# A change to a kernel

A Trainium2 kernel in Tile for eight cores. Each change is traced through the code before it is run; then its result is given, and at the end why.

## The reference

~~~python
import numpy as np
import jax
import jax.numpy as jnp
def _softmax(x, axis=-1):
    return jax.nn.softmax(x, axis=axis)
def _gelu(x):
    return jax.nn.gelu(x, approximate=True)
def _silu(x):
    return jax.nn.silu(x)
def _sigmoid(x):
    return jax.nn.sigmoid(x)
def _layernorm(x, axis=-1, eps=1e-05):
    m = jnp.mean(x, axis=axis, keepdims=True)
    v = jnp.var(x, axis=axis, keepdims=True)
    return (x - m) / jnp.sqrt(v + eps)
def _scatter_add(tgt, idx, src, axis=0):
    return tgt.at[idx].add(src)
def _segment_sum(src, seg, n):
    return jax.ops.segment_sum(src, seg, n)
kernel_name = 'mk_cond_resid_d2_seqx_r2_b13ec0'
def setup_float32(seed: int=0):
    np.random.seed(seed)
    _w = jnp.asarray
    def _rec_inputs():
        import jax
        import jax.numpy as jnp
        _rk = jax.random.key(0)
        x = -7.109e-05 + 0.9999 * jax.random.normal(jax.random.fold_in(_rk, 1), (8, 1024, 512), jnp.float32)
        _lenS = 1024 - jax.random.randint(jax.random.fold_in(_rk, 7), (8,), 0, max(1, 1024 // 4) + 1, jnp.int32)
        _lenS2 = 1024 - jax.random.randint(jax.random.fold_in(_rk, 8), (8,), 0, max(1, 1024 // 4) + 1, jnp.int32)
        cond_512 = 0.0061147 + 1.02565 * jax.random.normal(jax.random.fold_in(_rk, 11), (8, 256), jnp.float32)
        return (x, cond_512)
    x, cond_512 = _rec_inputs()
    def _L0_cond_setup():
        import jax, jax.numpy as jnp
        import numpy as np
        W_DIM = 256
        CLAMP = 256.0
        key = jax.random.key(0)
        ks = jax.random.split(key, 6)
        B, L, C = (8, 4096, 512)
        return {'x': jax.random.normal(ks[0], (B, L, C), dtype=jnp.float32), 'w': jax.random.normal(ks[1], (B, W_DIM), dtype=jnp.float32), 'weight': jax.random.normal(ks[2], (C, C), dtype=jnp.float32), 'bias': jax.random.normal(ks[3], (C,), dtype=jnp.float32), 'affine_w': jax.random.normal(ks[4], (C, W_DIM), dtype=jnp.float32), 'affine_b': jnp.ones((C,), dtype=jnp.float32)}
    _L0_cond_all = _L0_cond_setup()
    _L0_cond_in = {k: v for k, v in _L0_cond_all.items() if k in ('weight', 'bias', 'affine_w', 'affine_b')}
    del _L0_cond_all
    def _L1_cond_setup():
        import jax, jax.numpy as jnp
        import numpy as np
        import math
        HEAD_NUM = 16
        EPS = 1e-08
        def modulated_linear(x, s, aff_w, aff_b, w, b):
            style = s @ aff_w.T + aff_b
            w_mod = w[None, :, :] * style[:, None, :]
            demod = jax.lax.rsqrt(jnp.sum(w_mod * w_mod, axis=2) + EPS)
            w_mod = w_mod * demod[:, :, None]
            return jnp.einsum('bni,boi->bno', x, w_mod) + b
        key = jax.random.key(0)
        ks = jax.random.split(key, 6)
        B, N, F, S = (8, 512, 512, 256)
        return {'x': jax.random.normal(ks[0], (B, N, F), dtype=jnp.float32), 's': jax.random.normal(ks[1], (B, S), dtype=jnp.float32), 'k_aff_w': jax.random.normal(ks[2], (F, S), dtype=jnp.float32) * 0.02, 'k_aff_b': jnp.ones((F,), dtype=jnp.float32), 'k_w': jax.random.normal(ks[3], (F, F), dtype=jnp.float32) * 0.02, 'k_b': jnp.zeros((F,), dtype=jnp.float32), 'o_aff_w': jax.random.normal(ks[4], (F, S), dtype=jnp.float32) * 0.02, 'o_aff_b': jnp.ones((F,), dtype=jnp.float32), 'o_w': jax.random.normal(ks[5], (F, F), dtype=jnp.float32) * 0.02, 'o_b': jnp.zeros((F,), dtype=jnp.float32)}
    _L1_cond_all = _L1_cond_setup()
    _L1_cond_in = {k: v for k, v in _L1_cond_all.items() if k in ('k_aff_w', 'k_aff_b', 'k_w', 'k_b', 'o_aff_w', 'o_aff_b', 'o_w', 'o_b')}
    del _L1_cond_all
    return {'x': x, 'cond_512': cond_512, 'L0_cond_weight': _L0_cond_in['weight'], 'L0_cond_bias': _L0_cond_in['bias'], 'L0_cond_affine_w': _L0_cond_in['affine_w'], 'L0_cond_affine_b': _L0_cond_in['affine_b'], 'L1_cond_k_aff_w': _L1_cond_in['k_aff_w'], 'L1_cond_k_aff_b': _L1_cond_in['k_aff_b'], 'L1_cond_k_w': _L1_cond_in['k_w'], 'L1_cond_k_b': _L1_cond_in['k_b'], 'L1_cond_o_aff_w': _L1_cond_in['o_aff_w'], 'L1_cond_o_aff_b': _L1_cond_in['o_aff_b'], 'L1_cond_o_w': _L1_cond_in['o_w'], 'L1_cond_o_b': _L1_cond_in['o_b']}
def reference_float32(x, cond_512, L0_cond_weight, L0_cond_bias, L0_cond_affine_w, L0_cond_affine_b, L1_cond_k_aff_w, L1_cond_k_aff_b, L1_cond_k_w, L1_cond_k_b, L1_cond_o_aff_w, L1_cond_o_aff_b, L1_cond_o_w, L1_cond_o_b):
    import jax
    import jax.numpy as jnp
    def _L0_cond_ref(x, w, weight, bias, affine_w, affine_b):
        import jax, jax.numpy as jnp
        import numpy as np
        W_DIM = 256
        CLAMP = 256.0
        B, L, C = x.shape
        gain = 1.0 / np.sqrt(W_DIM).astype(np.float32)
        styles = w @ (affine_w * gain).T + affine_b
        ws = weight[None, :, :] * styles[:, None, :]
        dcoefs = jax.lax.rsqrt(jnp.sum(ws * ws, axis=2) + 1e-08)
        xm = x * styles[:, None, :]
        y = jnp.einsum('blc,oc->blo', xm, weight)
        y = y * dcoefs[:, None, :]
        y = jnp.clip(y + bias, -CLAMP, CLAMP)
        return y
    def _L1_cond_ref(x, s, k_aff_w, k_aff_b, k_w, k_b, o_aff_w, o_aff_b, o_w, o_b):
        import jax, jax.numpy as jnp
        import numpy as np
        import math
        HEAD_NUM = 16
        EPS = 1e-08
        def modulated_linear(x, s, aff_w, aff_b, w, b):
            style = s @ aff_w.T + aff_b
            w_mod = w[None, :, :] * style[:, None, :]
            demod = jax.lax.rsqrt(jnp.sum(w_mod * w_mod, axis=2) + EPS)
            w_mod = w_mod * demod[:, :, None]
            return jnp.einsum('bni,boi->bno', x, w_mod) + b
        B, N, F = x.shape
        H = HEAD_NUM
        D = F // H
        kx = modulated_linear(x, s, k_aff_w, k_aff_b, k_w, k_b)
        kx = kx.reshape(B, N, H, D)
        q = k = v = kx
        scores = jnp.einsum('bnhd,bnjd->bnhj', q, k) / math.sqrt(D)
        A = jax.nn.softmax(scores, axis=-1)
        out = jnp.einsum('bnhj,bnjd->bnhd', A, v).reshape(B, N, F)
        out = modulated_linear(out, s, o_aff_w, o_aff_b, o_w, o_b)
        return out
    x = x + _L0_cond_ref(x, cond_512, L0_cond_weight, L0_cond_bias, L0_cond_affine_w, L0_cond_affine_b)
    x = x + _L1_cond_ref(x, cond_512, L1_cond_k_aff_w, L1_cond_k_aff_b, L1_cond_k_w, L1_cond_k_b, L1_cond_o_aff_w, L1_cond_o_aff_b, L1_cond_o_w, L1_cond_o_b)
    return x
_drawn_inputs = setup_float32
def setup_float32(seed=0):
    import zlib
    import numpy as np
    out = dict(_drawn_inputs(seed))
    spreads = {'L0_cond_affine_b': (1.0, 0.2),
     'L1_cond_k_aff_b': (1.0, 0.2),
     'L1_cond_k_b': (0.0, 0.1),
     'L1_cond_o_aff_b': (1.0, 0.2),
     'L1_cond_o_b': (0.0, 0.1)}
    factors = {}
    for name, (base, spread) in spreads.items():
        noise = np.random.default_rng([zlib.crc32(name.encode()), seed]).standard_normal(out[name].shape)
        drawn = base * np.exp(spread * noise) if base else spread * noise
        out[name] = jnp.asarray(drawn.astype(out[name].dtype))
    for name, factor in factors.items():
        out[name] = (out[name] * factor).astype(out[name].dtype)
    return out
def setup_inputs():
    return {k: jnp.asarray(v).astype(jnp.bfloat16) for k, v in setup_float32(0).items()}
def reference(**inputs):
    out = reference_float32(**{k: v.astype(jnp.float32) for k, v in inputs.items()})
    return jax.tree.map(lambda v: v.astype(jnp.bfloat16), out)
~~~

## The kernel

This version passes the check below.

~~~python
import math
from contextlib import ExitStack
from concourse import mybir
from concourse.libnrt import PhysicalAddress, get_dma_mask_from_physical, logical_to_physical_core_id
from concourse.masks import make_identity
F32 = mybir.dt.float32
BF16 = mybir.dt.bfloat16
ACT = mybir.ActivationFunctionType
ALU = mybir.AluOpType
AX = mybir.AxisListType.X
P = 128
B, L, C, H, D = 8, 1024, 512, 16, 32
CT = C // P
CH = 256
NCH = L // CH
NB = 32
ALL = ("core_a", "core_b", "hbm")
SCALE = 1.0 / math.sqrt(D)
BIG = 30000.0
def input_shard_spec():
    return {"x": (ALL, None, None), "cond_512": (ALL, None)}
def kernel(tc, ins, outs):
    nc = tc.nc
    out = outs[0]
    x, cond = ins["x"], ins["cond_512"]
    Ws = [ins["L0_cond_weight"], ins["L1_cond_k_w"], ins["L1_cond_o_w"]]
    As = [ins["L0_cond_affine_w"], ins["L1_cond_k_aff_w"], ins["L1_cond_o_aff_w"]]
    vecs = [ins["L0_cond_affine_b"], ins["L0_cond_bias"], ins["L1_cond_k_aff_b"], ins["L1_cond_o_aff_b"]]
    k_b, o_b = ins["L1_cond_k_b"], ins["L1_cond_o_b"]
    with ExitStack() as st:
        const = st.enter_context(tc.tile_pool(name="const", bufs=1))
        work = st.enter_context(tc.tile_pool(name="work", bufs=2))
        rcv = st.enter_context(tc.tile_pool(name="rcv", bufs=1))
        psT = st.enter_context(tc.psum_pool(name="psT", bufs=2))
        psS = st.enter_context(tc.psum_pool(name="psS", bufs=2))
        psO = st.enter_context(tc.psum_pool(name="psO", bufs=1))
        oall = [const.tile([P, 4, CH], BF16, name=f"oall{n}") for n in range(NCH)]
        with tc.manual_schedule():
            body(tc, nc, const, work, psT, psS, psO, oall, x, cond, Ws, As, vecs, k_b, o_b)
        ev = [rcv.tile([P, B, 4, CH], BF16, name=f"ev{n}") for n in range(NCH)]
        pid = nc.sync.partition_id()
        with tc.collective(replica_groups=[list(range(8))], shared_outs=[e[:] for e in ev], sems=NCH) as cc:
            for arm in tc.SwitchCoreId([mybir.EngineType.Pool]):
                rank = arm.logical % 8
                first = arm.logical - rank
                phys = [logical_to_physical_core_id(first + r, arm.node_id_4, trn_type="TRN2") for r in range(8)]
                pa = PhysicalAddress.from_phys(phys[0])
                masks = [get_dma_mask_from_physical(ps, phys[0]) for ps in phys]
                total = sum(bin(m).count("1") for m in masks)
                for n in range(NCH):
                    cc.remote_dma(ev[n][:, rank], oall[n][:], remote_sem=cc.sems[n], pid=pa.pnc,
                                  routing_id=pa.rid, dma_engine_mask=masks[rank])
                if rank == 0:
                    for n in range(NCH):
                        cc.wait_inc(cc.sems[n], total, acquire=[ev[n][:]])
            with tc.If(pid == 0):
                for n in range(NCH):
                    for c in range(4):
                        for g in range(2):
                            t0 = CH * n + 64 * c
                            nc.sync.dma_start(
                                out=out[:, t0:t0 + 64, 256 * g:256 * g + 256].rearrange("b t o -> t b o"),
                                in_=ev[n][64 * g:64 * g + 64, :, c, :])
def body(tc, nc, const, work, psT, psS, psO, oall, x, cond, Ws, As, vecs, k_b, o_b):
    def tile(shape, dt, name):
        return const.tile(shape, dt, name=name)
    aff = [tile([P, CT, 256], BF16, f"aff{i}") for i in range(3)]
    Wn = [tile([P, CT, C], BF16, f"Wn{i}") for i in range(3)]
    xs = tile([P, 8, C], BF16, "xs")
    wbc = tile([P, 256], BF16, "wbc")
    vrow = tile([16, P], BF16, "vrow")
    krow = tile([16, 4, D], BF16, "krow")
    orow = tile([P, C], BF16, "orow")
    ident = tile([P, P], BF16, "ident")
    ones = tile([P, P], BF16, "ones")
    def ldw(eng, i):
        eng.dma_start(out=Wn[i][:], in_=Ws[i].rearrange("(t p) s -> p t s", p=P))
    def lda(eng, i):
        eng.dma_start(out=aff[i][:], in_=As[i].rearrange("(t p) s -> p t s", p=P))
    def ldv(eng, i):
        eng.dma_start(out=vrow[4 * i:4 * i + 4, :], in_=vecs[i].rearrange("(t p) -> t p", p=P))
    def ldx(eng, n):
        eng.dma_start(out=xs[:, 2 * n:2 * n + 2, :], in_=x[0, CH * n:CH * n + CH, :].rearrange("(t p) c -> p t c", p=P))
    mhalf = tile([P, CT], F32, "mhalf")
    nc.gpsimd.memset(mhalf[:], -0.5)
    nc.vector.memset(ones[:], 1.0)
    nc.vector.memset(orow[:], 0.0)
    make_identity(nc, ident[:])
    nc.sync.dma_start(out=wbc[:], in_=cond[0:1, :].to_broadcast([P, 256]))
    lda(nc.scalar, 0)
    ldv(nc.sync, 0)
    ldw(nc.scalar, 0)
    ldx(nc.sync, 0)
    ldv(nc.sync, 1)
    ldv(nc.sync, 2)
    ldv(nc.sync, 3)
    lda(nc.sync, 1)
    ldw(nc.sync, 1)
    ldx(nc.sync, 1)
    lda(nc.sync, 2)
    ldw(nc.sync, 2)
    ldx(nc.sync, 2)
    ldx(nc.sync, 3)
    for c in range(4):
        nc.sync.dma_start(out=krow[:, c, :], in_=k_b.rearrange("(h d) -> h d", h=H))
        nc.sync.dma_start(out=orow[32 * c:32 * c + 1, :], in_=o_b.rearrange("(a c) -> a c", a=1))
    i16 = tile([P, 16], BF16, "i16")
    blk = tile([P, 8], BF16, "blk")
    mask = tile([P, 2], F32, "mask")
    B16 = tile([P, P], BF16, "B16")
    vcol = tile([P, 16], F32, "vcol")
    kb4 = tile([P, H], F32, "kb4")
    style = tile([P, 3, CT], F32, "style")
    s2 = tile([P, 3, CT], BF16, "s2")
    demod = tile([P, 3, CT], F32, "demod")
    WT = [tile([P, CT, C], BF16, f"WT{i}") for i in range(3)]
    Wo4 = tile([P, 4, CT, C], BF16, "Wo4")
    Z3 = [tile([P, NB, 3, 16], BF16, f"Z{i}") for i in range(2)]
    V = [tile([P, NB, 33], BF16, f"V{i}") for i in range(2)]
    x1T = [tile([P, CT, CH], BF16, f"x1T{n}") for n in range(NCH)]
    gains = [1.0 / 16.0, 1.0, 1.0]
    vofs = [0, 8, 12]
    def do_style(i):
        for t in range(CT):
            junk = work.tile([P, 256], BF16, name="junk")
            nc.vector.tensor_tensor_reduce(
                out=junk[:], in0=aff[i][:, t, :], in1=wbc[:], op0=ALU.mult, op1=ALU.add,
                scale=gains[i], scalar=vcol[:, vofs[i] + t:vofs[i] + t + 1], accum_out=style[:, i, t:t + 1])
        nc.vector.tensor_mul(s2[:, i, :], style[:, i, :], style[:, i, :])
    def transposes(i):
        pt = psO.tile([P, CT, 1024], BF16, name="pO")
        for ct in range(CT):
            for ot in range(CT):
                nc.tensor.transpose(pt[:, ct, ot * P:(ot + 1) * P], Wn[i][:, ot, ct * P:(ct + 1) * P], ident[:])
        return pt
    def squares(i, pt):
        sq = work.tile([P, CT, C], BF16, name="sq")
        for ct in range(CT):
            nc.scalar.activation(sq[:, ct, :], pt[:, ct, 0:512], ACT.Square)
        return sq
    def demods(i, sq):
        pd = psS.tile([P, CT], F32, name="pS")
        for ot in range(CT):
            for ct in range(CT):
                nc.tensor.matmul(pd[:, ot:ot + 1], lhsT=sq[:, ct, ot * P:(ot + 1) * P], rhs=s2[:, i, ct:ct + 1],
                                 start=ct == 0, stop=ct == CT - 1)
        tmp = work.tile([P, CT], F32, name="tmp")
        nc.vector.tensor_scalar(out=tmp[:], in0=pd[:], scalar1=1e-8, scalar2=None, op0=ALU.add)
        nc.gpsimd.tensor_tensor(out=demod[:, i, :], in0=tmp[:], in1=mhalf[:], op=ALU.pow)
    def scaled(i):
        dg = work.tile([P, CT, P], BF16, name="dg")
        for ot in range(CT):
            nc.vector.tensor_scalar(out=dg[:, ot, :], in0=ident[:], scalar1=demod[:, i, ot:ot + 1], scalar2=None,
                                    op0=ALU.mult)
        pt = psO.tile([P, CT, 512], F32, name="pO")
        for ct in range(CT):
            for ot in range(CT):
                nc.tensor.matmul(pt[:, ct, ot * P:(ot + 1) * P], lhsT=Wn[i][:, ot, ct * P:(ct + 1) * P],
                                 rhs=dg[:, ot, :], start=True, stop=True, skip_group_check=True)
            if ct % 2:
                nc.vector.tensor_scalar(out=WT[i][:, ct, :], in0=pt[:, ct, :], scalar1=style[:, i, ct:ct + 1],
                                        scalar2=None, op0=ALU.mult)
            else:
                nc.scalar.activation(WT[i][:, ct, :], pt[:, ct, :], ACT.Copy, scale=style[:, i, ct:ct + 1])
    def xpose(n):
        xT = work.tile([P, CT, CH], BF16, name="xT")
        for j in range(2):
            pt = psT.tile([P, CT, P], BF16, name="pT")
            for ct in range(CT):
                nc.tensor.transpose(pt[:, ct, :], xs[:, 2 * n + j, ct * P:(ct + 1) * P], ident[:])
            nc.scalar.copy(out=xT[:, :, j * P:(j + 1) * P], in_=pt[:])
        return xT
    def l0(n, xT):
        for o2 in range(2):
            ps = psT.tile([P, 2, CH], F32, name="pT")
            y = work.tile([P, 2, CH], BF16, name="y")
            for k in range(2):
                ot = 2 * o2 + k
                for ct in range(CT):
                    nc.tensor.matmul(ps[:, k, :], lhsT=WT[0][:, ct, ot * P:(ot + 1) * P], rhs=xT[:, ct, :],
                                     start=ct == 0, stop=ct == CT - 1)
                nc.scalar.activation(y[:, k, :], ps[:, k, :], ACT.Identity, bias=vcol[:, 4 + ot:5 + ot],
                                     scale=demod[:, 0, ot:ot + 1])
            nc.vector.tensor_scalar(out=y[:], in0=y[:], scalar1=-256.0, scalar2=256.0, op0=ALU.max, op1=ALU.min)
            nc.vector.tensor_add(x1T[n][:, 2 * o2:2 * o2 + 2, :], y[:], xT[:, 2 * o2:2 * o2 + 2, :])
    def khalf(n, hh):
        Z = Z3[n % 2]
        kp = psT.tile([P, 8, 64], F32, name="pT")
        for h8 in range(8):
            h = 8 * hh + h8
            for ct in range(CT):
                for c in range(4):
                    nc.tensor.matmul(kp[32 * c:32 * c + 32, h8, :], lhsT=WT[1][:, ct, 32 * h:32 * h + 32],
                                     rhs=x1T[n][:, ct, 64 * c:64 * c + 64],
                                     start=ct == 0, stop=ct == CT - 1, skip_group_check=True)
        hs = slice(8 * hh, 8 * hh + 8)
        for t in range(2):
            nc.vector.tensor_tensor(out=Z[:, :, 2 * t, hs].rearrange("p b h -> p h b"),
                                    in0=kp[:].rearrange("p h (b t) -> p t h b", t=2)[:, t],
                                    in1=kb4[:, hs].unsqueeze(2).to_broadcast([P, 8, NB]), op=ALU.add)
    def scores(n):
        Z = Z3[n % 2]
        ps = psS.tile([P, NB, 16], F32, name="pS")
        for b in range(NB):
            for t in range(2):
                for c in range(4):
                    s = slice(32 * c, 32 * c + 32)
                    nc.tensor.matmul(ps[s, b, :], lhsT=Z[s, b, t:t + 2, :].rearrange("p a q -> p (a q)"),
                                     rhs=Z[s, b, 2 * t, :], start=b == 0 and t == 0, stop=False, skip_group_check=True)
        nm = work.tile([P, NB], BF16, name="nm")
        nc.vector.tensor_reduce(out=nm[:], in_=ps[:], axis=AX, op=ALU.max, negate=True)
        dm = work.tile([P, NB, 16], BF16, name="dm")
        nc.vector.tensor_tensor(out=dm[:], in0=i16[:].unsqueeze(1).to_broadcast([P, NB, 16]),
                                in1=nm[:].unsqueeze(2).to_broadcast([P, NB, 16]), op=ALU.mult)
        return ps, dm
    def softmax(n, ps, dm):
        Z, Vn = Z3[n % 2], V[n % 2]
        nc.tensor.matmul(ps[:].rearrange("p b q -> p (b q)"), lhsT=B16[:], rhs=dm[:].rearrange("p b q -> p (b q)"),
                         start=False, stop=True, skip_group_check=True)
        pbd = work.tile([P, NB, 2, 16], BF16, name="pbd")
        for t in range(2):
            nc.scalar.activation(pbd[:, :, t, :], ps[:], ACT.Exp, scale=SCALE, bias=mask[:, t:t + 1])
        nc.vector.transpose(out=Vn[:, :, 0:32], in_=Z[:, :, 0:3:2, :])
        return pbd
    def attn(n, pbd):
        Vn = V[n % 2]
        po = psO.tile([P, 4, 512], F32, name="pO")
        for b in range(NB):
            for c in range(4):
                s = slice(32 * c, 32 * c + 32)
                nc.tensor.matmul(po[s, b // 8, 33 * (b % 8):33 * (b % 8) + 33],
                                 lhsT=pbd[s, b, :, :].rearrange("p t q -> p (t q)"), rhs=Vn[s, b, :],
                                 start=True, stop=True, skip_group_check=True)
        av = po[:, :, 0:264].rearrange("p k (b d) -> p k b d", d=33)
        rd = work.tile([P, 4, 8], F32, name="rd")
        nc.vector.reciprocal(rd[:], av[:, :, :, 32])
        an = work.tile([P, 4, 8, D], BF16, name="an")
        nc.vector.tensor_tensor(out=an[:], in0=av[:, :, :, 0:32], in1=rd[:].unsqueeze(3).to_broadcast([P, 4, 8, D]),
                                op=ALU.mult)
        aT = work.tile([P, H, 64], BF16, name="aT")
        nc.vector.transpose(out=aT[:].rearrange("p h (b t) -> p b t h", t=2), in_=an[:].rearrange("p k b d -> p (k b d)"))
        return po, aT
    def oproj(n, po, aT):
        for c in range(4):
            for ft in range(CT):
                g = ft // 2
                o0 = 256 + 128 * (ft % 2)
                nc.tensor.matmul(po[64 * g:64 * g + 64, c, o0:o0 + 128],
                                 lhsT=x1T[n][:, ft, 64 * c:64 * c + 64], rhs=ident[:],
                                 start=ft % 2 == 0, stop=False, skip_group_check=True)
        for c in range(4):
            s = slice(32 * c, 32 * c + 32)
            for g in range(2):
                nc.tensor.matmul(po[64 * g:64 * g + 64, c, 256:512], lhsT=ones[s, 0:64], rhs=orow[s, 256 * g:256 * g + 256],
                                 start=False, stop=False, skip_group_check=True)
        for h in range(H):
            for c in range(4):
                s = slice(32 * c, 32 * c + 32)
                for g in range(2):
                    nc.tensor.matmul(po[64 * g:64 * g + 64, c, 256:512], lhsT=aT[s, h, :],
                                     rhs=Wo4[s, h % 4, h // 4, 256 * g:256 * g + 256],
                                     start=False, stop=h == H - 1, skip_group_check=True)
        nc.scalar.copy(out=oall[n][:], in_=po[:, :, 256:512])
    with nc.allow_low_precision("sums of one 1 and zeros"):
        nc.vector.tensor_reduce(out=i16[:], in_=ident[:].rearrange("p (a q) -> p q a", q=16), axis=AX, op=ALU.add)
        nc.vector.tensor_reduce(out=blk[:], in_=ident[:].rearrange("p (a q) -> p a q", q=16), axis=AX, op=ALU.add)
    nc.vector.tensor_reduce(out=mask[:], in_=blk[:].rearrange("p (a t) -> p t a", t=2), axis=AX, op=ALU.add)
    nc.vector.tensor_scalar(out=mask[:], in0=mask[:], scalar1=-1.0, scalar2=BIG, op0=ALU.add, op1=ALU.mult)
    nc.vector.tensor_copy(out=B16[:].rearrange("p (a q) -> p a q", q=16), in_=blk[:].unsqueeze(2).to_broadcast([P, 8, 16]))
    for i in range(2):
        nc.gpsimd.memset(Z3[i][:, :, 1, :], 0.0)
        nc.gpsimd.memset(V[i][:, :, 32:33], 1.0)
    pt0 = transposes(0)
    pv = psT.tile([P, 16], BF16, name="pT")
    nc.tensor.transpose(pv[:], vrow[:], ident[0:16, 0:16])
    nc.vector.tensor_copy(out=vcol[:], in_=pv[:])
    xT0 = xpose(0)
    do_style(0)
    for ct in range(CT):
        nc.vector.tensor_scalar(out=WT[0][:, ct, :], in0=pt0[:, ct, 0:512], scalar1=style[:, 0, ct:ct + 1],
                                scalar2=None, op0=ALU.mult)
    sq0 = squares(0, pt0)
    demods(0, sq0)
    do_style(1)
    l0(0, xT0)
    pt1 = transposes(1)
    sq1 = squares(1, pt1)
    xT1 = xpose(1)
    demods(1, sq1)
    scaled(1)
    l0(1, xT1)
    pk = psT.tile([P, H], BF16, name="pT")
    nc.tensor.transpose(pk[:], krow[:].rearrange("h c d -> h (c d)"), ident[0:16, 0:16])
    nc.vector.tensor_copy(out=kb4[:], in_=pk[:])
    khalf(0, 0)
    khalf(0, 1)
    do_style(2)
    pt2 = transposes(2)
    sq2 = squares(2, pt2)
    demods(2, sq2)
    scaled(2)
    for c in range(4):
        for r in range(4):
            nc.sync.dma_start(out=Wo4[32 * c:32 * c + 32, r], in_=WT[2][32 * r:32 * r + 32])
    prev = None
    for n in range(NCH):
        ps, dm = scores(n)
        if n + 1 < NCH:
            khalf(n + 1, 0)
        pbd = softmax(n, ps, dm)
        if prev is not None:
            oproj(n - 1, *prev)
        if n + 1 < NCH:
            khalf(n + 1, 1)
        prev = attn(n, pbd)
        if n + 2 < NCH:
            l0(n + 2, xpose(n + 2))
    oproj(NCH - 1, *prev)
~~~

## The check

Each version is built for the chip and then run in the instruction-level simulator with its race detector on. The run must end, and the outputs must be finite and agree with the reference within bounds. A version can fail by a data race, a semaphore race, a deadlock, NaN or inf, wrong values, a read of memory that it has not written, or a refusal by the build. The simulator fills memory that was never written with NaN and refuses most reads of bytes that still belong to an earlier tile. Tile gives a tile its slot at its first write; tiles of one tag take their slots in the order in which the code first writes them, while other ready work may be reordered; a deadlock over slots is found when the kernel is built.

## Change 1, to the kernel above

~~~diff
--- before.py
+++ after.py
@@ -11,9 +11,10 @@
 P = 128
 B, L, C, H, D = 8, 1024, 512, 16, 32
 CT = C // P
-CH = 256
+CH = 512
 NCH = L // CH
-NB = 32
+NS = 4
+NG = 16
 ALL = ("core_a", "core_b", "hbm")
 SCALE = 1.0 / math.sqrt(D)
 BIG = 30000.0
@@ -25,21 +26,22 @@
     x, cond = ins["x"], ins["cond_512"]
     Ws = [ins["L0_cond_weight"], ins["L1_cond_k_w"], ins["L1_cond_o_w"]]
     As = [ins["L0_cond_affine_w"], ins["L1_cond_k_aff_w"], ins["L1_cond_o_aff_w"]]
-    vecs = [ins["L0_cond_affine_b"], ins["L0_cond_bias"], ins["L1_cond_k_aff_b"], ins["L1_cond_o_aff_b"]]
-    k_b, o_b = ins["L1_cond_k_b"], ins["L1_cond_o_b"]
+    vecs = [ins["L0_cond_affine_b"], ins["L0_cond_bias"], ins["L1_cond_k_aff_b"], ins["L1_cond_k_b"],
+            ins["L1_cond_o_aff_b"]]
+    o_b = ins["L1_cond_o_b"]
     with ExitStack() as st:
         const = st.enter_context(tc.tile_pool(name="const", bufs=1))
         work = st.enter_context(tc.tile_pool(name="work", bufs=2))
         rcv = st.enter_context(tc.tile_pool(name="rcv", bufs=1))
         psT = st.enter_context(tc.psum_pool(name="psT", bufs=2))
-        psS = st.enter_context(tc.psum_pool(name="psS", bufs=2))
-        psO = st.enter_context(tc.psum_pool(name="psO", bufs=1))
-        oall = [const.tile([P, 4, CH], BF16, name=f"oall{n}") for n in range(NCH)]
+        psX = st.enter_context(tc.psum_pool(name="psX", bufs=3))
+        pieces = [(0, 0, C), (1, 0, 256), (1, 256, 512)]
+        oall = [const.tile([P, 4, o1 - o0], BF16, name=f"oall{n}_{o0}") for n, o0, o1 in pieces]
         with tc.manual_schedule():
-            body(tc, nc, const, work, psT, psS, psO, oall, x, cond, Ws, As, vecs, k_b, o_b)
-        ev = [rcv.tile([P, B, 4, CH], BF16, name=f"ev{n}") for n in range(NCH)]
+            body(tc, nc, const, work, psT, psX, oall, x, cond, Ws, As, vecs, o_b)
+        ev = [rcv.tile([P, B, 4, o1 - o0], BF16, name=f"ev{n}_{o0}") for n, o0, o1 in pieces]
         pid = nc.sync.partition_id()
-        with tc.collective(replica_groups=[list(range(8))], shared_outs=[e[:] for e in ev], sems=NCH) as cc:
+        with tc.collective(replica_groups=[list(range(8))], shared_outs=[e[:] for e in ev], sems=len(pieces)) as cc:
             for arm in tc.SwitchCoreId([mybir.EngineType.Pool]):
                 rank = arm.logical % 8
                 first = arm.logical - rank
@@ -47,29 +49,31 @@
                 pa = PhysicalAddress.from_phys(phys[0])
                 masks = [get_dma_mask_from_physical(ps, phys[0]) for ps in phys]
                 total = sum(bin(m).count("1") for m in masks)
-                for n in range(NCH):
-                    cc.remote_dma(ev[n][:, rank], oall[n][:], remote_sem=cc.sems[n], pid=pa.pnc,
+                for i, (n, o0, o1) in enumerate(pieces):
+                    cc.remote_dma(ev[i][:, rank], oall[i][:], remote_sem=cc.sems[i], pid=pa.pnc,
                                   routing_id=pa.rid, dma_engine_mask=masks[rank])
                 if rank == 0:
-                    for n in range(NCH):
-                        cc.wait_inc(cc.sems[n], total, acquire=[ev[n][:]])
+                    for i, (n, o0, o1) in enumerate(pieces):
+                        cc.wait_inc(cc.sems[i], total, acquire=[ev[i][:]])
             with tc.If(pid == 0):
-                for n in range(NCH):
-                    for c in range(4):
-                        for g in range(2):
-                            t0 = CH * n + 64 * c
-                            nc.sync.dma_start(
-                                out=out[:, t0:t0 + 64, 256 * g:256 * g + 256].rearrange("b t o -> t b o"),
-                                in_=ev[n][64 * g:64 * g + 64, :, c, :])
-def body(tc, nc, const, work, psT, psS, psO, oall, x, cond, Ws, As, vecs, k_b, o_b):
+                for i, (n, o0, o1) in enumerate(pieces):
+                    dst = out[:, CH * n:CH * n + CH, :].rearrange("b (p q) o -> p b q o", q=4)
+                    if o1 - o0 == C:
+                        for hb in range(2):
+                            bs = slice(4 * hb, 4 * hb + 4)
+                            nc.sync.dma_start(out=dst[:, bs].rearrange("p b q o -> p b (q o)"),
+                                              in_=ev[i][:, bs].rearrange("p b q o -> p b (q o)"))
+                    else:
+                        for q in range(4):
+                            nc.sync.dma_start(out=dst[:, :, q, o0:o1], in_=ev[i][:, :, q])
+def body(tc, nc, const, work, psT, psX, oall, x, cond, Ws, As, vecs, o_b):
     def tile(shape, dt, name):
         return const.tile(shape, dt, name=name)
-    aff = [tile([P, CT, 256], BF16, f"aff{i}") for i in range(3)]
-    Wn = [tile([P, CT, C], BF16, f"Wn{i}") for i in range(3)]
-    xs = tile([P, 8, C], BF16, "xs")
+    aff = [const.tile([P, CT, 256], BF16, name="aff", bufs=2) for i in range(3)]
+    Wn = [const.tile([P, CT, C], BF16, name="Wn", bufs=2) for i in range(3)]
+    xs = tile([P, 2 * NCH, 2, C], BF16, "xs")
     wbc = tile([P, 256], BF16, "wbc")
-    vrow = tile([16, P], BF16, "vrow")
-    krow = tile([16, 4, D], BF16, "krow")
+    vrow = tile([20, P], BF16, "vrow")
     orow = tile([P, C], BF16, "orow")
     ident = tile([P, P], BF16, "ident")
     ones = tile([P, P], BF16, "ones")
@@ -80,7 +84,8 @@
     def ldv(eng, i):
         eng.dma_start(out=vrow[4 * i:4 * i + 4, :], in_=vecs[i].rearrange("(t p) -> t p", p=P))
     def ldx(eng, n):
-        eng.dma_start(out=xs[:, 2 * n:2 * n + 2, :], in_=x[0, CH * n:CH * n + CH, :].rearrange("(t p) c -> p t c", p=P))
+        eng.dma_start(out=xs[:, 2 * n:2 * n + 2].rearrange("p a e c -> p a (e c)"),
+                      in_=x[0, CH * n:CH * n + CH, :].rearrange("(a p e) c -> p a (e c)", p=P, e=2))
     mhalf = tile([P, CT], F32, "mhalf")
     nc.gpsimd.memset(mhalf[:], -0.5)
     nc.vector.memset(ones[:], 1.0)
@@ -94,32 +99,30 @@
     ldv(nc.sync, 1)
     ldv(nc.sync, 2)
     ldv(nc.sync, 3)
+    ldv(nc.sync, 4)
     lda(nc.sync, 1)
     ldw(nc.sync, 1)
     ldx(nc.sync, 1)
     lda(nc.sync, 2)
     ldw(nc.sync, 2)
-    ldx(nc.sync, 2)
-    ldx(nc.sync, 3)
     for c in range(4):
-        nc.sync.dma_start(out=krow[:, c, :], in_=k_b.rearrange("(h d) -> h d", h=H))
         nc.sync.dma_start(out=orow[32 * c:32 * c + 1, :], in_=o_b.rearrange("(a c) -> a c", a=1))
     i16 = tile([P, 16], BF16, "i16")
     blk = tile([P, 8], BF16, "blk")
-    mask = tile([P, 2], F32, "mask")
+    mP = tile([P, 4], F32, "mP")
+    mL = tile([P, 4], F32, "mL")
     B16 = tile([P, P], BF16, "B16")
-    vcol = tile([P, 16], F32, "vcol")
-    kb4 = tile([P, H], F32, "kb4")
+    E32 = tile([P, D], BF16, "E32")
+    vcol = tile([P, 20], F32, "vcol")
     style = tile([P, 3, CT], F32, "style")
     s2 = tile([P, 3, CT], BF16, "s2")
     demod = tile([P, 3, CT], F32, "demod")
     WT = [tile([P, CT, C], BF16, f"WT{i}") for i in range(3)]
     Wo4 = tile([P, 4, CT, C], BF16, "Wo4")
-    Z3 = [tile([P, NB, 3, 16], BF16, f"Z{i}") for i in range(2)]
-    V = [tile([P, NB, 33], BF16, f"V{i}") for i in range(2)]
+    Zp = [tile([P, P, 48], BF16, f"Zp{i}") for i in range(NCH)]
     x1T = [tile([P, CT, CH], BF16, f"x1T{n}") for n in range(NCH)]
     gains = [1.0 / 16.0, 1.0, 1.0]
-    vofs = [0, 8, 12]
+    vofs = [0, 8, 16]
     def do_style(i):
         for t in range(CT):
             junk = work.tile([P, 256], BF16, name="junk")
@@ -128,18 +131,18 @@
                 scale=gains[i], scalar=vcol[:, vofs[i] + t:vofs[i] + t + 1], accum_out=style[:, i, t:t + 1])
         nc.vector.tensor_mul(s2[:, i, :], style[:, i, :], style[:, i, :])
     def transposes(i):
-        pt = psO.tile([P, CT, 1024], BF16, name="pO")
+        pt = psX.tile([P, CT, C], BF16, name="pX")
         for ct in range(CT):
             for ot in range(CT):
                 nc.tensor.transpose(pt[:, ct, ot * P:(ot + 1) * P], Wn[i][:, ot, ct * P:(ct + 1) * P], ident[:])
         return pt
     def squares(i, pt):
-        sq = work.tile([P, CT, C], BF16, name="sq")
+        sq = work.tile([P, CT, C], BF16, name="sq", bufs=1)
         for ct in range(CT):
-            nc.scalar.activation(sq[:, ct, :], pt[:, ct, 0:512], ACT.Square)
+            nc.scalar.activation(sq[:, ct, :], pt[:, ct, :], ACT.Square)
         return sq
     def demods(i, sq):
-        pd = psS.tile([P, CT], F32, name="pS")
+        pd = psT.tile([P, CT], F32, name="pT")
         for ot in range(CT):
             for ct in range(CT):
                 nc.tensor.matmul(pd[:, ot:ot + 1], lhsT=sq[:, ct, ot * P:(ot + 1) * P], rhs=s2[:, i, ct:ct + 1],
@@ -147,172 +150,222 @@
         tmp = work.tile([P, CT], F32, name="tmp")
         nc.vector.tensor_scalar(out=tmp[:], in0=pd[:], scalar1=1e-8, scalar2=None, op0=ALU.add)
         nc.gpsimd.tensor_tensor(out=demod[:, i, :], in0=tmp[:], in1=mhalf[:], op=ALU.pow)
+    def styled(i, pt):
+        for ct in range(CT):
+            nc.vector.tensor_scalar(out=WT[i][:, ct, :], in0=pt[:, ct, :], scalar1=style[:, i, ct:ct + 1],
+                                    scalar2=None, op0=ALU.mult)
     def scaled(i):
-        dg = work.tile([P, CT, P], BF16, name="dg")
+        dg = work.tile([P, CT, P], BF16, name="dg", bufs=1)
         for ot in range(CT):
             nc.vector.tensor_scalar(out=dg[:, ot, :], in0=ident[:], scalar1=demod[:, i, ot:ot + 1], scalar2=None,
                                     op0=ALU.mult)
-        pt = psO.tile([P, CT, 512], F32, name="pO")
         for ct in range(CT):
+            pt = psT.tile([P, 512], F32, name="pT")
             for ot in range(CT):
-                nc.tensor.matmul(pt[:, ct, ot * P:(ot + 1) * P], lhsT=Wn[i][:, ot, ct * P:(ct + 1) * P],
+                nc.tensor.matmul(pt[:, ot * P:(ot + 1) * P], lhsT=Wn[i][:, ot, ct * P:(ct + 1) * P],
                                  rhs=dg[:, ot, :], start=True, stop=True, skip_group_check=True)
             if ct % 2:
-                nc.vector.tensor_scalar(out=WT[i][:, ct, :], in0=pt[:, ct, :], scalar1=style[:, i, ct:ct + 1],
+                nc.vector.tensor_scalar(out=WT[i][:, ct, :], in0=pt[:], scalar1=style[:, i, ct:ct + 1],
                                         scalar2=None, op0=ALU.mult)
             else:
-                nc.scalar.activation(WT[i][:, ct, :], pt[:, ct, :], ACT.Copy, scale=style[:, i, ct:ct + 1])
+                nc.scalar.activation(WT[i][:, ct, :], pt[:], ACT.Copy, scale=style[:, i, ct:ct + 1])
     def xpose(n):
         xT = work.tile([P, CT, CH], BF16, name="xT")
-        for j in range(2):
+        for c in range(4):
+            cc, ch = c // 2, c % 2
             pt = psT.tile([P, CT, P], BF16, name="pT")
             for ct in range(CT):
-                nc.tensor.transpose(pt[:, ct, :], xs[:, 2 * n + j, ct * P:(ct + 1) * P], ident[:])
-            nc.scalar.copy(out=xT[:, :, j * P:(j + 1) * P], in_=pt[:])
+                nc.tensor.transpose(pt[:, ct, :], xs[:, 2 * n + ch, cc, ct * P:(ct + 1) * P], ident[:])
+            nc.scalar.copy(out=xT[:, :, c * P:(c + 1) * P], in_=pt[:])
         return xT
-    def l0(n, xT):
-        for o2 in range(2):
-            ps = psT.tile([P, 2, CH], F32, name="pT")
-            y = work.tile([P, 2, CH], BF16, name="y")
-            for k in range(2):
-                ot = 2 * o2 + k
-                for ct in range(CT):
-                    nc.tensor.matmul(ps[:, k, :], lhsT=WT[0][:, ct, ot * P:(ot + 1) * P], rhs=xT[:, ct, :],
-                                     start=ct == 0, stop=ct == CT - 1)
-                nc.scalar.activation(y[:, k, :], ps[:, k, :], ACT.Identity, bias=vcol[:, 4 + ot:5 + ot],
-                                     scale=demod[:, 0, ot:ot + 1])
+    def l0(n, xT, ots):
+        for ot in ots:
+            ps = psT.tile([P, CH], F32, name="pT")
+            y = work.tile([P, CH], BF16, name="y")
+            for ct in range(CT):
+                nc.tensor.matmul(ps[:], lhsT=WT[0][:, ct, ot * P:(ot + 1) * P], rhs=xT[:, ct, :],
+                                 start=ct == 0, stop=ct == CT - 1)
+            nc.scalar.activation(y[:], ps[:], ACT.Identity, bias=vcol[:, 4 + ot:5 + ot], scale=demod[:, 0, ot:ot + 1])
             nc.vector.tensor_scalar(out=y[:], in0=y[:], scalar1=-256.0, scalar2=256.0, op0=ALU.max, op1=ALU.min)
-            nc.vector.tensor_add(x1T[n][:, 2 * o2:2 * o2 + 2, :], y[:], xT[:, 2 * o2:2 * o2 + 2, :])
-    def khalf(n, hh):
-        Z = Z3[n % 2]
-        kp = psT.tile([P, 8, 64], F32, name="pT")
-        for h8 in range(8):
-            h = 8 * hh + h8
+            nc.vector.tensor_add(x1T[n][:, ot, :], y[:], xT[:, ot, :])
+    kTs = {}
+    def kproj(n, ots):
+        if n not in kTs:
+            kTs[n] = work.tile([P, CT, CH], BF16, name="kT", bufs=1)
+        kT = kTs[n]
+        for ot in ots:
+            ps = psT.tile([P, CH], F32, name="pT")
             for ct in range(CT):
-                for c in range(4):
-                    nc.tensor.matmul(kp[32 * c:32 * c + 32, h8, :], lhsT=WT[1][:, ct, 32 * h:32 * h + 32],
-                                     rhs=x1T[n][:, ct, 64 * c:64 * c + 64],
-                                     start=ct == 0, stop=ct == CT - 1, skip_group_check=True)
-        hs = slice(8 * hh, 8 * hh + 8)
-        for t in range(2):
-            nc.vector.tensor_tensor(out=Z[:, :, 2 * t, hs].rearrange("p b h -> p h b"),
-                                    in0=kp[:].rearrange("p h (b t) -> p t h b", t=2)[:, t],
-                                    in1=kb4[:, hs].unsqueeze(2).to_broadcast([P, 8, NB]), op=ALU.add)
-    def scores(n):
-        Z = Z3[n % 2]
-        ps = psS.tile([P, NB, 16], F32, name="pS")
-        for b in range(NB):
-            for t in range(2):
-                for c in range(4):
-                    s = slice(32 * c, 32 * c + 32)
-                    nc.tensor.matmul(ps[s, b, :], lhsT=Z[s, b, t:t + 2, :].rearrange("p a q -> p (a q)"),
-                                     rhs=Z[s, b, 2 * t, :], start=b == 0 and t == 0, stop=False, skip_group_check=True)
-        nm = work.tile([P, NB], BF16, name="nm")
-        nc.vector.tensor_reduce(out=nm[:], in_=ps[:], axis=AX, op=ALU.max, negate=True)
-        dm = work.tile([P, NB, 16], BF16, name="dm")
-        nc.vector.tensor_tensor(out=dm[:], in0=i16[:].unsqueeze(1).to_broadcast([P, NB, 16]),
-                                in1=nm[:].unsqueeze(2).to_broadcast([P, NB, 16]), op=ALU.mult)
-        return ps, dm
-    def softmax(n, ps, dm):
-        Z, Vn = Z3[n % 2], V[n % 2]
-        nc.tensor.matmul(ps[:].rearrange("p b q -> p (b q)"), lhsT=B16[:], rhs=dm[:].rearrange("p b q -> p (b q)"),
-                         start=False, stop=True, skip_group_check=True)
-        pbd = work.tile([P, NB, 2, 16], BF16, name="pbd")
-        for t in range(2):
-            nc.scalar.activation(pbd[:, :, t, :], ps[:], ACT.Exp, scale=SCALE, bias=mask[:, t:t + 1])
-        nc.vector.transpose(out=Vn[:, :, 0:32], in_=Z[:, :, 0:3:2, :])
-        return pbd
-    def attn(n, pbd):
-        Vn = V[n % 2]
-        po = psO.tile([P, 4, 512], F32, name="pO")
-        for b in range(NB):
+                nc.tensor.matmul(ps[:], lhsT=WT[1][:, ct, ot * P:(ot + 1) * P], rhs=x1T[n][:, ct, :],
+                                 start=ct == 0, stop=ct == CT - 1)
+            nc.scalar.activation(kT[:, ot, :], ps[:], ACT.Identity, bias=vcol[:, 12 + ot:13 + ot],
+                                 scale=demod[:, 1, ot:ot + 1])
+    Lt = {}
+    def select(n, rs):
+        kT = kTs[n]
+        for r in rs:
+            sr = slice(32 * r, 32 * r + 32)
+            ps = psT.tile([P, CT, P], F32, name="pT")
             for c in range(4):
-                s = slice(32 * c, 32 * c + 32)
-                nc.tensor.matmul(po[s, b // 8, 33 * (b % 8):33 * (b % 8) + 33],
-                                 lhsT=pbd[s, b, :, :].rearrange("p t q -> p (t q)"), rhs=Vn[s, b, :],
+                nc.tensor.matmul(ps[32 * c:32 * c + 32], lhsT=ident[sr, sr],
+                                 rhs=kT[sr, :, P * c:P * c + P], start=True, stop=True, skip_group_check=True)
+            zo = Zp[n][:, :, r:16:4].rearrange("p t i -> p i t")
+            if r % 2:
+                nc.vector.tensor_copy(out=zo, in_=ps[:])
+            else:
+                nc.scalar.copy(out=zo, in_=ps[:])
+    def expand(n, s):
+        Lt[n, s] = work.tile([P, 32, 4, 16], BF16, name="L", bufs=2)
+        ts = slice(32 * s, 32 * s + 32)
+        for c in range(4):
+            nc.vector.tensor_scalar(out=Lt[n, s][:, :, c, :], in0=Zp[n][:, ts, 0:16], scalar1=mL[:, c:c + 1], scalar2=None,
+                                    op0=ALU.mult)
+    def scores(n, s):
+        px = psX.tile([P, 2, 512], F32, name="pX")
+        for g in range(NG):
+            for e in range(2):
+                t = 32 * s + 2 * g + e
+                nc.tensor.matmul(px[64 * e:64 * e + 64, g // 8, 48 * (g % 8):48 * (g % 8) + 48],
+                                 lhsT=Lt[n, s][:, t - 32 * s].rearrange("p c j -> p (c j)"), rhs=Zp[n][:, t, :],
+                                 start=g % 8 == 0, stop=False, skip_group_check=True)
+        sv = px[:, :, 0:384].rearrange("p k (g w) -> p k g w", w=48)
+        nm = work.tile([P, 2, 8], BF16, name="nm", bufs=3)
+        nc.vector.tensor_reduce(out=nm[:], in_=sv[:, :, :, 0:16], axis=AX, op=ALU.max, negate=True)
+        dm = work.tile([P, NG, 16], BF16, name="dm", bufs=3)
+        nc.vector.tensor_tensor(out=dm[:], in0=i16[:].unsqueeze(1).to_broadcast([P, NG, 16]),
+                                in1=nm[:].rearrange("p k g -> p (k g)").unsqueeze(2).to_broadcast([P, NG, 16]),
+                                op=ALU.mult)
+        Vn = V[s % 3]
+        nc.scalar.copy(out=Vn[:, :, 0:32].rearrange("p (k g) d -> p k g d", k=2), in_=sv[:, :, :, 16:48])
+        return px, sv, dm, Vn
+    V = [tile([P, NG, 33], BF16, f"V{i}") for i in range(3)]
+    def softmax(px, sv, dm, Vn):
+        for k in range(2):
+            nc.tensor.matmul(sv[:, k, :, 0:16], lhsT=B16[:], rhs=dm[:, 8 * k:8 * k + 8, :], start=False, stop=True,
+                             skip_group_check=True)
+        pe = work.tile([P, 2, 8, 16], BF16, name="pe", bufs=3)
+        nc.scalar.activation(pe[:], sv[:, :, :, 0:16], ACT.Exp, scale=SCALE)
+        pbd = work.tile([P, NG, 4, 16], BF16, name="pbd", bufs=3)
+        for c in range(4):
+            nc.vector.tensor_scalar(out=pbd[:, :, c, :], in0=pe[:].rearrange("p k g q -> p (k g) q"),
+                                    scalar1=mP[:, c:c + 1], scalar2=None, op0=ALU.mult)
+        return px, pbd, Vn
+    aTs = {}
+    def attn(n, s, px, pbd, Vn):
+        if s == 0:
+            aTs[n] = work.tile([P, H, P], BF16, name="aT")
+        for g in range(NG):
+            for e in range(2):
+                es = slice(64 * e, 64 * e + 64)
+                nc.tensor.matmul(px[es, g // 8, 33 * (g % 8):33 * (g % 8) + 33],
+                                 lhsT=pbd[es, g].rearrange("p c q -> p (c q)"), rhs=Vn[es, g, :],
                                  start=True, stop=True, skip_group_check=True)
-        av = po[:, :, 0:264].rearrange("p k (b d) -> p k b d", d=33)
-        rd = work.tile([P, 4, 8], F32, name="rd")
+        av = px[:, :, 0:264].rearrange("p k (g d) -> p k g d", d=33)
+        rd = work.tile([P, 2, 8], F32, name="rd")
         nc.vector.reciprocal(rd[:], av[:, :, :, 32])
-        an = work.tile([P, 4, 8, D], BF16, name="an")
-        nc.vector.tensor_tensor(out=an[:], in0=av[:, :, :, 0:32], in1=rd[:].unsqueeze(3).to_broadcast([P, 4, 8, D]),
+        an = work.tile([P, 2, 8, D], BF16, name="an")
+        nc.vector.tensor_tensor(out=an[:], in0=av[:, :, :, 0:32], in1=rd[:].unsqueeze(3).to_broadcast([P, 2, 8, D]),
                                 op=ALU.mult)
-        aT = work.tile([P, H, 64], BF16, name="aT")
-        nc.vector.transpose(out=aT[:].rearrange("p h (b t) -> p b t h", t=2), in_=an[:].rearrange("p k b d -> p (k b d)"))
-        return po, aT
-    def oproj(n, po, aT):
-        for c in range(4):
-            for ft in range(CT):
-                g = ft // 2
-                o0 = 256 + 128 * (ft % 2)
-                nc.tensor.matmul(po[64 * g:64 * g + 64, c, o0:o0 + 128],
-                                 lhsT=x1T[n][:, ft, 64 * c:64 * c + 64], rhs=ident[:],
-                                 start=ft % 2 == 0, stop=False, skip_group_check=True)
-        for c in range(4):
-            s = slice(32 * c, 32 * c + 32)
-            for g in range(2):
-                nc.tensor.matmul(po[64 * g:64 * g + 64, c, 256:512], lhsT=ones[s, 0:64], rhs=orow[s, 256 * g:256 * g + 256],
-                                 start=False, stop=False, skip_group_check=True)
-        for h in range(H):
-            for c in range(4):
-                s = slice(32 * c, 32 * c + 32)
-                for g in range(2):
-                    nc.tensor.matmul(po[64 * g:64 * g + 64, c, 256:512], lhsT=aT[s, h, :],
-                                     rhs=Wo4[s, h % 4, h // 4, 256 * g:256 * g + 256],
-                                     start=False, stop=h == H - 1, skip_group_check=True)
-        nc.scalar.copy(out=oall[n][:], in_=po[:, :, 256:512])
+        nc.vector.transpose(out=aTs[n][:].rearrange("p h (e u) -> p u e h", e=2)[:, 16 * s:16 * s + 16],
+                            in_=an[:].rearrange("p k g d -> p (k g d)"))
+    def ostart(n, o0, o1):
+        w = o1 - o0
+        pq = psX.tile([P, 2, 512], F32, name="pX")
+        pt = [psT.tile([P, 512], F32, name="pT") for _ in range(2)]
+        po = [pq[:, 0, 0:w], pq[:, 1, 0:w], pt[0][:, 0:w], pt[1][:, 0:w]]
+        xv = x1T[n][:].rearrange("p f (a e u g) -> p f a g e u", a=2, e=2, g=2)
+        for Q in range(4):
+            g, cc = Q // 2, Q % 2
+            for i, ft in enumerate(range(o0 // P, o1 // P)):
+                nc.tensor.matmul(po[Q][:, i * P:(i + 1) * P], lhsT=xv[:, ft, cc, g], rhs=ident[:],
+                                 start=i == 0, stop=False, skip_group_check=True)
+        for Q in range(4):
+            s = slice(32 * Q, 32 * Q + 32)
+            nc.tensor.matmul(po[Q], lhsT=ones[s, :], rhs=orow[s, o0:o1], start=False, stop=False, skip_group_check=True)
+        return po
+    def oheads(n, po, o0, o1, hs):
+        for h in hs:
+            for Q in range(4):
+                s = slice(32 * Q, 32 * Q + 32)
+                nc.tensor.matmul(po[Q], lhsT=aTs[n][s, h, :], rhs=Wo4[s, h % 4, h // 4, o0:o1],
+                                 start=False, stop=h == H - 1, skip_group_check=True)
+    def oend(i, po):
+        for Q in range(4):
+            if Q % 2:
+                nc.vector.tensor_copy(out=oall[i][:, Q], in_=po[Q])
+            else:
+                nc.scalar.copy(out=oall[i][:, Q], in_=po[Q])
     with nc.allow_low_precision("sums of one 1 and zeros"):
         nc.vector.tensor_reduce(out=i16[:], in_=ident[:].rearrange("p (a q) -> p q a", q=16), axis=AX, op=ALU.add)
         nc.vector.tensor_reduce(out=blk[:], in_=ident[:].rearrange("p (a q) -> p a q", q=16), axis=AX, op=ALU.add)
-    nc.vector.tensor_reduce(out=mask[:], in_=blk[:].rearrange("p (a t) -> p t a", t=2), axis=AX, op=ALU.add)
-    nc.vector.tensor_scalar(out=mask[:], in0=mask[:], scalar1=-1.0, scalar2=BIG, op0=ALU.add, op1=ALU.mult)
+        nc.vector.tensor_reduce(out=E32[:], in_=ident[:].rearrange("p (a q) -> p q a", q=D), axis=AX, op=ALU.add)
+    nc.vector.tensor_reduce(out=mP[:], in_=blk[:].rearrange("p (a t) -> p t a", t=4), axis=AX, op=ALU.add)
+    nc.vector.tensor_reduce(out=mL[:], in_=blk[:].rearrange("p (a t) -> p a t", t=2), axis=AX, op=ALU.add)
     nc.vector.tensor_copy(out=B16[:].rearrange("p (a q) -> p a q", q=16), in_=blk[:].unsqueeze(2).to_broadcast([P, 8, 16]))
-    for i in range(2):
-        nc.gpsimd.memset(Z3[i][:, :, 1, :], 0.0)
+    for i in range(3):
         nc.gpsimd.memset(V[i][:, :, 32:33], 1.0)
+    for n in range(NCH):
+        nc.gpsimd.tensor_copy(out=Zp[n][:, :, 16:48], in_=E32[:].unsqueeze(1).to_broadcast([P, P, D]))
     pt0 = transposes(0)
-    pv = psT.tile([P, 16], BF16, name="pT")
-    nc.tensor.transpose(pv[:], vrow[:], ident[0:16, 0:16])
+    pv = psT.tile([P, 20], BF16, name="pT")
+    nc.tensor.transpose(pv[:], vrow[:], ident[0:20, 0:20])
     nc.vector.tensor_copy(out=vcol[:], in_=pv[:])
-    xT0 = xpose(0)
+    xTA = xpose(0)
     do_style(0)
-    for ct in range(CT):
-        nc.vector.tensor_scalar(out=WT[0][:, ct, :], in0=pt0[:, ct, 0:512], scalar1=style[:, 0, ct:ct + 1],
-                                scalar2=None, op0=ALU.mult)
+    styled(0, pt0)
     sq0 = squares(0, pt0)
     demods(0, sq0)
+    pt1 = transposes(1)
     do_style(1)
-    l0(0, xT0)
-    pt1 = transposes(1)
+    l0(0, xTA, range(4))
+    styled(1, pt1)
     sq1 = squares(1, pt1)
-    xT1 = xpose(1)
     demods(1, sq1)
-    scaled(1)
-    l0(1, xT1)
-    pk = psT.tile([P, H], BF16, name="pT")
-    nc.tensor.transpose(pk[:], krow[:].rearrange("h c d -> h (c d)"), ident[0:16, 0:16])
-    nc.vector.tensor_copy(out=kb4[:], in_=pk[:])
-    khalf(0, 0)
-    khalf(0, 1)
+    xTB = xpose(1)
+    kproj(0, range(4))
+    l0(1, xTB, range(2))
+    select(0, range(4))
+    expand(0, 0)
+    expand(0, 1)
     do_style(2)
     pt2 = transposes(2)
-    sq2 = squares(2, pt2)
-    demods(2, sq2)
-    scaled(2)
-    for c in range(4):
-        for r in range(4):
-            nc.sync.dma_start(out=Wo4[32 * c:32 * c + 32, r], in_=WT[2][32 * r:32 * r + 32])
-    prev = None
-    for n in range(NCH):
-        ps, dm = scores(n)
-        if n + 1 < NCH:
-            khalf(n + 1, 0)
-        pbd = softmax(n, ps, dm)
-        if prev is not None:
-            oproj(n - 1, *prev)
-        if n + 1 < NCH:
-            khalf(n + 1, 1)
-        prev = attn(n, pbd)
-        if n + 2 < NCH:
-            l0(n + 2, xpose(n + 2))
-    oproj(NCH - 1, *prev)
+    ex = [(n, s) for n in range(NCH) for s in range(NS)]
+    sc, sm = {}, {}
+    po = None
+    for i in range(len(ex) + 1):
+        if i == 4:
+            select(1, range(4))
+            expand(1, 0)
+            expand(1, 1)
+        if i < len(ex):
+            sc[i] = scores(*ex[i])
+        if i in (0, 1):
+            expand(0, i + 2)
+        if i in (4, 5):
+            expand(1, i - 2)
+        if i == 0:
+            sq2 = squares(2, pt2)
+            demods(2, sq2)
+        if i == 1:
+            scaled(2)
+            for c in range(4):
+                for r in range(4):
+                    nc.sync.dma_start(out=Wo4[32 * c:32 * c + 32, r], in_=WT[2][32 * r:32 * r + 32])
+        if i == 2:
+            l0(1, xTB, range(2, 4))
+        if i == 3:
+            kproj(1, range(4))
+        if i >= 1:
+            attn(*ex[i - 1], *sm.pop(i - 1))
+        if i == 5:
+            po = ostart(0, 0, C)
+        if 5 <= i <= 8:
+            oheads(0, po, 0, C, range(4 * (i - 5), 4 * (i - 5) + 4))
+        if i == 8:
+            oend(0, po)
+        if i < len(ex):
+            sm[i] = softmax(*sc.pop(i))
+    for o0 in (0, 256):
+        po = ostart(1, o0, o0 + 256)
+        oheads(1, po, o0, o0 + 256, range(H))
+        oend(1 + o0 // 256, po)
~~~

### Trace

1. The diff, hunk by hunk.
 - Constants: `CH = 512`, so `NCH = 2`; `NS = 4`, `NG = 16`.
 - `vecs` gains `k_b` in position 3. Pools become psT (2 bufs) and psX (3 bufs). `pieces` gives three `oall`, three `ev` and three semaphores.
 - Output DMAs use token = 4p+q.
 - `aff` and `Wn` become tags with `bufs=2`; `xs` is `[P,4,2,C]`; `vrow` has 20 rows; `krow` and its DMAs go.
 - New tiles: `mP`, `mL`, `E32`, `Zp`, and three `V`.
 - `transposes` moves to psX and `demods` to psT; `styled` is new; `scaled` takes one psT bank per `ct`.
 - `xpose`, `l0`, `kproj`, `select`, `expand`, `scores`, `softmax`, `attn`, `ostart`/`oheads`/`oend` are rewritten.
 - The main loop has nine trips, with `scores(i)` issued before `attn(i-1)`.

2. PSUM. psT holds 2 × 2 KiB. Each psX tile is `[P,2,512]` F32 or `[P,4,512]` BF16, 4 KiB or two banks, times three. The sum is 2+6 = 8 banks, which is exactly the memory.

3. SBUF in bytes per partition.
 - Const: oall 8192, aff 4096, Wn 8192, xs 8192, WT 12288, Wo4 16384, Zp 24576, x1T 8192, V 3168, wbc/vrow/orow/ident/ones 2304, small tiles about 736. Sum 96320.
 - Work: junk 1024, sq 4096, tmp 64, dg 1024, xT 8192, y 2048, kT 4096, L 8192, nm 96, dm 1536, pe 1536, pbd 6144, rd 128, an 2048, aT 8192. Sum 48416.
 - rcv: 32768+16384+16384 = 65536.
 - Total 210272, against about 208 KiB. It fits with about 2,500 bytes over.

4. Does the `bufs=2` rotation of `aff` and `Wn` lock? `lda(nc.sync, 2)` needs `aff[0]` free, so it waits for `do_style(0)`. That needs `wbc`, `vcol` and `aff[0]`, whose loads precede it on sync or sit on scalar. `ldw(nc.sync, 2)` waits for `transposes(0)`, whose `Wn[0]` comes from scalar. `ldx(nc.sync, 1)` stands ahead of both. The entries behind them on sync (orow, Wo4, outputs) are not needed by those readers, so there is no cycle.

5. psX slots: pt0→0, pt1→1, pt2→2, px0→0, px1→1, px2→2 (pt2 is last read by `squares(2, pt2)` at i=0), px3→0 (attn 0 at i=1), px4→1, px5→2, `ostart(0)` at i=5→0 (attn 3 at i=4), px6→1 (attn 4 at i=5), px7→2. The last two `ostart` calls take 1 and 2, after attn 6 and attn 7. Every predecessor is finished earlier in the code. `ostart(0)` also holds both psT slots from i=5 to i=8; the last other psT users are `kproj(1)` at i=3 and `select(1)` at i=4. No deadlock.

6. Token mapping. `xs[p,2n+a,e]` is token 256a+2p+e. Column c·128+i of xT is therefore token 256(c%2)+2i+c//2. `ostart` reads column 256cc+128e+2u+g, that is token 4(64e+u)+(2g+cc): row m=64e+u, Q=2g+cc, token 4m+Q. This equals `dst`'s `(p q)`, q=4.

7. `select`: with `ident[sr, sr]`, ps[32c+d, ot, i] is k of column 128c+i, head 4ot+r, and lands at `Zp[..., r:16:4]`. `mL[p,c]` is p//32==c. In `scores`, row 64e+16c+j has S[j,q] in columns 0:16 and, through `E32`, k[j,d] in 16:48. `gpsimd.tensor_copy` fills 16:48, SBUF only, before use.

8. Written bits. `start=g % 8 == 0` clears a bank's two quadrants once for each e; later matmuls overwrite clear columns, as the Trainium skill's PSUM page describes for one `first_mm` per bank and quadrant with disjoint columns. The `B16` matmul with `start=False` then meets set bits and adds −max, using the symmetry of S. `mP` keeps (p//16)%4==c, so `pbd` is block diagonal. This closes.

9. Row tiles. `oheads` uses row tile Q into bank Q of four distinct banks. `attn` pairs rows 64e with partitions 64e, so quadrants differ. The PSUM page's measured collision concerns the same bank and quadrant. No conflict here.

10. Transposes in `attn`: quadrant Qd=2e+c//2, in-block row 16(c%2)+h, written to column 64(c%2)+16s+G. With t=2(16s+G)+e this agrees with step 6. `Wo4[s, h%4, h//4]` holds head h. Consistent.

11. Work-tag lifetimes. L (2 bufs): `expand(0,2)` follows `scores(0)`, and `expand(1,0)` at i=4 reuses the slot read by scores(2). kT (1 buf): `kproj(1)` at i=3 follows `select(0)`. pbd, pe, dm with 3 bufs span two trips. All close.

12. `V` is not a rotating tag but three fixed tiles, chosen by `Vn = V[s % 3]`. Is a tile rewritten before `attn` has read it? `scores(i)` writes it, and `attn(i)` reads it at trip i+1, after `scores(i+1)`. So consecutive trips need different tiles.
 - i=0: s=0, V0. i=1: s=1, V1, then attn 0 reads V0. i=2: s=2, V2, then attn 1 reads V1. i=3: s=3, 3%3=0, V0, then attn 2 reads V2.
 - i=4: `ex[4]=(1,0)`, s=0, V0 again. `sc[i] = scores(*ex[i])` runs first and its `nc.scalar.copy(out=Vn[:, :, 0:32]...)` overwrites V0; only then does `attn(*ex[i - 1], *sm.pop(i - 1))` read V0 for (0,3).
 - i=5..8: V1, V2, V0 follow and adjacent trips differ.
 The index uses s, not the running i, and NS=4 is not a multiple of 3.

13. What does that yield? V0 is one tile, so Tile's tracking orders the copy before the later read; it is no race, and the bytes are written and finite. `attn(0,3)` combines the probabilities of (0,3) with the values of (1,0). That is t=96..127 in all four column groups, 128 of 512 tokens of chunk 0, an eighth of each core's tokens. The denominator column of ones is unaffected, so results stay finite. The attention branch is demodulated to about unit size beside a residual of similar size, so the error is of the order of the output itself.

14. Forecast: space, banks, slots and layouts close. The V0 reuse at i=4 is certain on every schedule that obeys the code order, and nothing earlier stops the run. The run should end with finite but wrong outputs for an eighth of the tokens.

Verdict before the run: it gives wrong values (chance of passing: 3 in 100).

### Result

The version gave wrong values.

~~~text
AssertionError: relative error 2.619079e-01 > 2e-2
assert 0.2619079180175429 < 0.02
~~~

## Trying a fix

Step 12 found the fault: 3%3 and 0%3 both choose V0 for trips 3 and 4. The relative error 2.619079e-01 fits step 13's 128 wrong tokens of 1024. The index must count trips across chunks, so `NS * n + s` replaces `s`.

~~~diff
--- before.py
+++ after.py
@@ -236,5 +236,5 @@
                                 in1=nm[:].rearrange("p k g -> p (k g)").unsqueeze(2).to_broadcast([P, NG, 16]),
                                 op=ALU.mult)
-        Vn = V[s % 3]
+        Vn = V[(NS * n + s) % 3]
         nc.scalar.copy(out=Vn[:, :, 0:32].rearrange("p (k g) d -> p k g d", k=2), in_=sv[:, :, :, 16:48])
         return px, sv, dm, Vn
~~~

The eight trips now take V0, V1, V2, V0, V1, V2, V0, V1, so adjacent trips always differ. At trip 4 the copy goes to V1, last read by attn(0,1) at trip 2. The tiles, the space and the ones column stay the same. A second numerical fault could have hidden behind the first, but the error's size agrees with an eighth of the tokens alone. Chance of passing: 93 in 100.

The patched version passed the check.

The pass confirms that the index was the fault; the patched version was not run on a chip. The patch cures it and gives up nothing: three `V` tiles and the order with `scores` first remain. The phrase "must count trips across chunks" above is too strong as a rule: four `V` tiles indexed by `s % 4` would also keep neighbouring trips apart. No other hunk was tested alone.

## Why change 1 failed

The rule is from the code: where the next trip's write is issued before this trip's read, the slot must differ between neighbouring trips, at a chunk boundary too. Before the change `softmax(n)` filled `V[n % 2]` and `attn(n)` read it before the next fill was issued. The program itself asks for the wrong operand in order, so a chip would compute the same wrong values.

The trace in hindsight. The forecast was right, by the true cause: step 12 decided it, and step 13 counted the tokens. Two phrases of steps 12 and 11 are false. Step 12, "i=5..8: V1, V2, V0 follow": `scores` runs only while `i < len(ex)`, so these are i=5, 6 and 7. Step 11, "pbd, pe, dm with 3 bufs span two trips": only `pbd` does; `dm` is last read by `softmax` in its own trip and `pe` is written and read inside `softmax`. The space sum of step 3 recounts to 210272 of about 212,800 bytes. The patched version changes one line, so its pass in the simulator bears out the closings on space, slots, layouts and written bits there.

To carry over. When a software-pipelined loop indexes a fixed list of buffers by hand, evaluate the index across the boundary between outer iterations, and check that neighbouring trips get different buffers wherever the next write is issued before the last read.
